# A change to a kernel

A Trainium2 kernel in raw Bass. Each change is traced through the code before it is run; then its result is given, and at the end why.

## The inputs

From the reference program:

~~~python
kernel_name = 'mk_perceiver_d1_seqx_r2_7116a6'
~~~

The reference program's inputs, by name, type and shape:

~~~text
x: float32 [1, 512, 512]
ctx_1024: float32 [1, 8192, 512]
L0_xattn_gamma_x: float32 [512]
L0_xattn_beta_x: float32 [512]
L0_xattn_gamma_l: float32 [512]
L0_xattn_beta_l: float32 [512]
L0_xattn_Wq: float32 [512, 512]
L0_xattn_Wkv: float32 [512, 1024]
L0_xattn_Wo: float32 [512, 512]
L0_attn_Wq: float32 [8, 512, 512]
L0_attn_bq: float32 [8, 512]
L0_attn_Wk: float32 [8, 512, 512]
L0_attn_bk: float32 [8, 512]
L0_attn_Wv: float32 [8, 512, 512]
L0_attn_bv: float32 [8, 512]
L0_attn_Wo: float32 [8, 512, 512]
L0_attn_bo: float32 [8, 512]
L0_attn_ln1_s: float32 [8, 512]
L0_attn_ln1_b: float32 [8, 512]
L0_attn_Wf1: float32 [8, 512, 2048]
L0_attn_bf1: float32 [8, 2048]
L0_attn_Wf2: float32 [8, 2048, 512]
L0_attn_bf2: float32 [8, 512]
L0_attn_ln2_s: float32 [8, 512]
L0_attn_ln2_b: float32 [8, 512]
L0_ffn_controller: float32 [512, 16, 4]
L0_ffn_f1: float32 [512, 16, 4, 64]
L0_ffn_f2: float32 [16, 4, 64, 512]
L0_ffn_bias: float32 [16, 4, 64]
~~~

## The kernel

This version passes the check below. Parts that the changes do not touch are left out, as marked.

~~~python
from contextlib import ExitStack
import numpy as np
import concourse.bass as bass
from concourse import mybir
F32 = mybir.dt.float32
F16 = mybir.dt.float16
BF16 = mybir.dt.bfloat16
ALU = mybir.AluOpType
ACT = mybir.ActivationFunctionType
AX_X = mybir.AxisListType.X
P = 128
TOK = 512
D = 512
TT = TOK // P
CH = D // P
HD = 64
PAIRS = D // (2 * HD)
CTX = 8192
BLK = 512
CTX_BLOCKS = CTX // BLK
KB = CTX_BLOCKS + TOK // BLK
# ... lines 22 to 27 left out
XWO = 3
# ... lines 29 to 32 left out
PIECES = 4 * STAGES
# ... lines 34 to 44 left out
def rows(w, first, count):
    return w[:, first:first + count].rearrange("p a n -> p (a n)").bitcast(F32)
def product3(pe, out, lhs, rhs, first, last, **kw):
    (lh, ll), (rh, rl) = lhs, rhs
    pe.matmul(out, lh, rh, start=first, stop=False, **kw)
    pe.matmul(out, lh, rl, start=False, stop=False, **kw)
    return pe.matmul(out, ll, rh, start=False, stop=last, **kw)
def latents_phase(k):
    nc = k.nc
    sems = []
    with ExitStack() as ctx:
        def sb(name, shape, dt):
            return ctx.enter_context(nc.sbuf_tensor(name, shape, dt))
# ... lines 58 to 77 left out
        tp = [ctx.enter_context(nc.psum_tensor(f"tp{i}", [P, TOK], F32)) for i in range(2)]
        mm = [ctx.enter_context(nc.psum_tensor(f"mm{i}", [P, 512], F32)) for i in range(4)]
# ... lines 80 to 91 left out
        with nc.Block() as block:
            @block.sync
            def _(sp):
# ... lines 95 to 104 left out
                for rows, tile in km_rows(0):
                    sp.dma_start(k.km[1][rows, :], kt_hi[tile[0], tile[1], :]).then_inc(km_in, 16)
# ... lines 107 to 117 left out
            def _(pool):
                g = nc.gpsimd
                g.memset(k.ident[:], 0.0).then_inc(zeroed, 1)
# ... lines 121 to 132 left out
            def _(dve):
# ... lines 134 to 171 left out
                for p in range(PAIRS):
                    dve.wait_ge(mm_ready, p + 1)
                    dve.wait_ge(hi_copied, 4 * (p + 1))
                    for s in range(2):
                        rows = slice(HD * s, HD * (s + 1))
# ... lines 177 to 196 left out
                for n in range(2):
                    v.tensor_copy(k.bias_cols[:, n * CH:(n + 1) * CH],
                                  tp[n][:].rearrange("p (c n) -> p c n", n=P)[:, :, 0]).then_inc(cols_copied, 1)
            @block.scalar
            def _(act):
# ... lines 202 to 215 left out
                for p in range(PAIRS):
                    act.wait_ge(mm_ready, PAIRS + p + 1)
                    a.activation(kt_hi[:, p, :], mm[p % 4][:], ACT.Copy).then_inc(hi_copied, 1)
                    act.wait_ge(w_scaled, p + 1)
                    a.activation(k.wg_hi[:, p, :], wkv_g[:, p, :], ACT.Copy).then_inc(wg_hi_done, 1)
                for n in range(2):
                    act.wait_ge(mm_ready, 2 * PAIRS + n + 1)
                    a.activation(k.kv_bias[:, n * D:(n + 1) * D], mm[n][:], ACT.Copy).then_inc(bias_copied, 1)
            @block.tensor
            def _(pe):
                t_ = nc.tensor
# ... lines 227 to 257 left out
                for t in range(TT):
# ... lines 259 to 262 left out
                    for c in range(CH):
                        rows = slice(t * P, (t + 1) * P)
# ... lines 265 to 273 left out
def context_phase(k):
    nc = k.nc
    with ExitStack() as ctx:
        def sb(name, shape, dt):
            return ctx.enter_context(nc.sbuf_tensor(name, shape, dt))
        def sem(name):
            return ctx.enter_context(nc.semaphore(name))
        def pb(name, shape, dt):
            return ctx.enter_context(nc.psum_tensor(name, shape, dt))
# ... lines 283 to 292 left out
        tp = [pb(f"c_tp{n}", [P, BLK], F32) for n in range(2)]
# ... lines 294 to 308 left out
        units, w_in, w_hi, w_lo = (nc.alloc_semaphore(n) for n in ("c_units", "c_w_in", "c_w_hi", "c_w_lo"))
        k.spare_semaphores += [units, w_in, w_hi, w_lo]
# ... lines 311 to 344 left out
        with nc.Block() as block:
            @block.sync
            def _(sp):
# ... lines 348 to 359 left out
                def body(i, u):
# ... lines 361 to 380 left out
                    if not before_end(i, u, 1):
                        sp.wait_ge(w_lo, 4 * EARLY_CHUNKS)
# ... lines 383 to 396 left out
                    if u == 0 and 1 <= i <= EARLY_CHUNKS:
                        if i > 1:
                            sp.wait_ge(w_lo, 4 * (i - 1))
# ... lines 400 to 406 left out
            def _(pool):
# ... lines 408 to 412 left out
                def body(i, u):
# ... lines 414 to 432 left out
                    if has_pieces(i, u):
                        for n in range(4):
                            pool.wait_ge(w_hi, 4 * i + n - 3)
                            g.tensor_tensor(lo_pieces[:, piece_at(i, n), :], k.res[:, n:n + 1, :],
                                            hi_pieces[:, piece_at(i, n), :], ALU.subtract).then_inc(w_lo, 1)
                over_blocks(pool, body)
            @block.vector
            def _(dve):
# ... lines 441 to 462 left out
                def low(i, u, c):
                    b = 2 * i + u
                    dve.wait_ge(xt_hi_done, CH * b + c + 1)
                    v.tensor_tensor(xt_lo[u][:, c, :], tp[c % 2][:], xt_hi[u][:, c, :],
                                    ALU.subtract).then_inc(xt_lo_done, 1)
# ... lines 468 to 484 left out
                for c in range(CH):
                    low(0, 0, c)
                norm_stats(0, 1)
                def body(i, u):
# ... lines 489 to 491 left out
                    if isinstance(i, int) and (i, u) == (HALF_BLOCKS - 1, 1):
                        dve.wait_ge(w_lo, 4 * EARLY_CHUNKS)
# ... lines 494 to 496 left out
                    def late_max(j):
                        if late:
                            unit_max(earlier_units(b) + TT + j, column(j, KB + b - 1 if late[1] else b))
# ... lines 500 to 502 left out
                    if before_end(i, u, 1):
                        low(*after(i, u, 1), 0)
                        low(*after(i, u, 1), 1)
# ... lines 506 to 509 left out
                    if before_end(i, u, 1):
                        low(*after(i, u, 1), 2)
                    late_max(2)
                    if before_end(i, u, 1):
                        low(*after(i, u, 1), 3)
# ... lines 515 to 517 left out
            def _(act):
                a = nc.scalar
                def high(i, u, c):
                    b = 2 * i + u
                    act.wait_ge(tp_ready, CH * b + c + 1)
                    a.activation(xt_hi[u][:, c, :], tp[c % 2][:], ACT.Copy).then_inc(xt_hi_done, 1)
# ... lines 524 to 538 left out
                def body(i, u):
# ... lines 540 to 556 left out
                    if has_pieces(i, u):
                        act.wait_ge(w_in, 16 * i)
                        for n in range(4):
                            a.activation(hi_pieces[:, piece_at(i, n), :], k.res[:, n:n + 1, :], ACT.Copy).then_inc(w_hi, 1)
                over_blocks(act, body)
            @block.tensor
            def _(pe):
                t_ = nc.tensor
                def transposes(i, u, c):
# ... lines 566 to 570 left out
                    for t in range(SUB):
                        m = t_.transpose(tp[c % 2][:, t * P:(t + 1) * P], xn[:, t, c * P:(c + 1) * P], k.ident[:])
                    m.then_inc(tp_ready, 1)
                def keys(i, u, tile):
# ... lines 575 to 578 left out
                    cols = slice(tile * P, (tile + 1) * P)
                    for c in range(CH):
                        m = product3(t_, pj[tile][:], (k.wg_hi[:, c, cols], k.wg_lo[:, c, cols]),
                                     (xt_hi[u][:, c, :], xt_lo[u][:, c, :]), c == 0, c == CH - 1)
                    m.then_inc(k_ready, 1)
                def values(i, u, t):
                    pe.wait_ge(k_mult, 8 * (2 * i + u) + 2 * t + 2)
                    rows_ = slice(t * P, (t + 1) * P)
                    for c in range(CH):
                        m = product3(t_, pj[t][:], (xt_hi[u][:, c, rows_], xt_lo[u][:, c, rows_]),
                                     (k.wg_hi[:, c, D:], k.wg_lo[:, c, D:]), c == 0, c == CH - 1)
                    m.then_inc(v_ready, 1)
                def unit_max(index, pair, slot, j, loads):
# ... lines 592 to 595 left out
                    for s in range(2):
                        part = slice(s * HD, (s + 1) * HD)
                        m = t_.matmul(mx[:, s, :], k.q_hi[part, 2 * pair + s, j * P:(j + 1) * P], km[slot][part, :],
# ... lines 599 to 633 left out
def attention_phase(k):
    nc = k.nc
    STEPS = KB * SUB
    P_BUFS = 4
    CUT = [1024 - P] * (PAIRS - 1) + [TOK]
    FIRST_PIECE = KB - PIECES
    TURN = KB - 2
    with ExitStack() as ctx:
        def sb(name, shape, dt):
            return ctx.enter_context(nc.sbuf_tensor(name, shape, dt))
        def sem(name):
            return ctx.enter_context(nc.semaphore(name))
        def pb(name, shape, dt):
            return ctx.enter_context(nc.psum_tensor(name, shape, dt))
        ka, kh, k_loaded, km = k.ka, k.kh, k.k_loaded, k.km
        vb = [sb(f"vb{n}", [P, SUB, P], F32) for n in range(2)]
        probs = [w[:].rearrange("p c n -> p (c n)").bitcast(F32) for w in (k.xt_hi, k.xt_lo, k.f_hi, k.f_lo)]
        sums = [rows(k.h_lo, 8, 4), slots(k.wt_lo, 0, 1, F32, 2 * TOK)[:, 0]]
        rmax = sb("rmax", [P, UNITS], F32)
        rneg = sb("rneg", [P, UNITS], F32)
        zero = sb("zero", [P, P], F16)
        o_sum, o_raw = (slots(w, 1, 2, F32, D) for w in (k.wt_hi, k.wt_lo))
        o_inv, o_t = rows(k.h_lo, 12, 2), rows(k.h_lo, 14, 2)
        sc = [pb(f"sc{n}", [P, 2 * TOK], F32) for n in range(2)]
        mx = pb("mx", [P, 2, BLK], F32)
        pv = pb("pv", [P, TOK], F32)
        side = pb("side", [P, TOK], F32)
        v_loaded = [sem(f"a_v_loaded{n}") for n in range(2)]
        m_loaded = [sem(f"m_loaded{n}") for n in range(2)]
        consts = sem("a_consts")
        scores_ready, exp_done, pv_done = (sem(n) for n in ("scores_ready", "exp_done", "pv_done"))
        mx_ready, mx_done, rmax_done, rneg_done, rows_ready, rows_done = (sem(n) for n in (
            "mx_ready", "mx_done", "rmax_done", "rneg_done", "rows_ready", "rows_done"))
# ... lines 667 to 670 left out
        oh_done, ol_done = sem("oh_done"), sem("ol_done")
        w_staged, w_hi, w_lo = sem("a_w_staged"), sem("a_w_hi"), sem("a_w_lo")
        hi_pieces, lo_pieces, staged_pieces = (w[:].rearrange("p a c n -> p (a c) n") for w in (k.wt_hi, k.wt_lo, k.stage))
# ... lines 674 to 677 left out
        def max_memory(x):
            if isinstance(x, int) and x < 2:
                return x
            return 2 if isinstance(x, int) and x == KB - 1 else x + 1
        def max_column(q, x):
            return KB + x if q % 2 and isinstance(x, int) and x < 2 else x
        with nc.Block() as block:
            @block.sync
            def _(sp):
                def load_v(p, b, n):
                    sp.dma_start(vb[n][:], k.values[p * KB + b]).then_inc(v_loaded[n], 16)
# ... lines 689 to 693 left out
                def two_on(p, b):
                    return (p, b + 2) if not isinstance(b, int) or b + 2 < KB else (p + 1, b + 2 - KB)
                def block_done(p, b, n):
                    g = p * KB + b
# ... lines 698 to 717 left out
                assert KB % 2 and PAIRS == 4
                for p in range(PAIRS):
                    for b in range(2):
                        block_done(p, b, (p * KB + b) % 2)
                    load_weights(p, 2)
                    with sp.Fori(1, (KB - 5) // 2) as i:
                        for u in range(2):
                            block_done(p, 2 * i + u, (p * KB + u) % 2)
                    load_weights(p + 1, 0)
                    for b in range(KB - 5, KB):
                        block_done(p, b, (p * KB + b) % 2)
                        if b == KB - 3:
                            load_weights(p + 1, 1)
            @block.gpsimd
            def _(pool):
# ... lines 733 to 735 left out
                for p in range(PAIRS):
                    if p >= 2:
                        pool.wait_ge(sums_ready, p - 1)
                    mine = slice(0, CUT[p])
# ... lines 740 to 742 left out
                    with pool.Fori(0, KB) as b:
# ... lines 744 to 750 left out
            def _(dve):
                v = nc.vector
                maxima = k.pmax[:].rearrange("p (s q) b -> p s (q b)", s=2)
                def tile_max(p, b, j):
                    q, x = max_block(p, b)
                    if q < PAIRS:
                        dve.wait_ge(mx_ready, TT * (p * KB + b) + j + 1)
                        v.tensor_reduce(maxima[:, :, bass.ds(j * MAX_COLS + max_column(q, x), 1)], mx[:], AX_X, ALU.max)\
                            .then_inc(mx_done, 1)
                def pair_max(p):
                    if p:
                        dve.wait_ge(mx_done, 1 + TT * (KB * p - 2))
                        dve.wait_ge(rneg_done, p)
                    first = 2 * (p % 2)
                    v.tensor_reduce(rmax[:], k.pmax[:, :, first:first + KB], AX_X, ALU.max).then_inc(rmax_done, 1)
                def row_sum(p, b, j):
                    step = p * STEPS + SUB * b + j
                    mine = slice(CUT[p], 2 * TOK)
# ... lines 769 to 773 left out
                def weight_low(p, b):
                    n = b - FIRST_PIECE - 1
                    dve.wait_ge(w_hi, n + 1)
                    at = bass.ds(4 * XWO + n, 1)
                    v.tensor_tensor(lo_pieces[:, at, :], staged_pieces[:, bass.ds(n, 1), :],
                                    hi_pieces[:, at, :], ALU.subtract).then_inc(w_lo, 1)
                def block_work(p, b, piece):
                    for j in range(SUB):
                        tile_max(p, b, j)
                        row_sum(p, b, j)
                        if piece and j == 1:
                            weight_low(p, b)
                def out_scale(p, half, total, raw):
                    part = slice(half * TOK // 2, (half + 1) * TOK // 2)
                    v.reciprocal(o_inv[:, part], total[:, part]).then_inc(out_inv, 1)
                    dve.wait_ge(out_inv, 2 * p + half + 1)
                    if p and not half:
                        dve.wait_ge(oh_done, p)
                        dve.wait_ge(ol_done, p)
                    v.tensor_tensor(o_t[:, part], raw[:, part], o_inv[:, part], ALU.mult).then_inc(out_scaled, 1)
                def out_low(p):
                    dve.wait_ge(oh_done, p + 1)
                    v.scalar_tensor_tensor(out=k.o_lo[:, p, :], in0=o_t, scalar=k.bias_cols[:, CH + p:CH + p + 1],
                                           in1=k.o_hi[:, p, :], op0=ALU.add, op1=ALU.subtract).then_inc(ol_done, 1)
# ... lines 798 to 800 left out
                for p in range(PAIRS):
                    if p >= 2:
                        dve.wait_ge(sums_ready, p - 1)
                    v.memset(sums[p % 2][:, CUT[p]:2 * TOK], 0.0).then_inc(dve_cleared, 1)
                    dve.wait_ge(dve_cleared, p + 1)
                    if p == PAIRS - 1:
# ... lines 807 to 813 stand in the diff
                                dve.wait_ge(sums_copied, n + 1)
                                if n and not half:
                                    out_low(n - 1)
# ... lines 817 to 823 stand in the diff
                    pair_max(p + 1)
                    for b in range(TURN, KB):
                        block_work(p, b, False)
                dve.wait_ge(sums_ready, PAIRS)
                for half in range(2):
                    out_scale(PAIRS - 1, half, side, pv)
                out_low(PAIRS - 1)
            @block.scalar
            def _(act):
# ... lines 833 to 844 left out
                def exponential(p, b, j):
# ... lines 846 to 850 left out
                    a.activation(probs[j][:], sc[j % 2][:], ACT.Exp).then_inc(exp_done, 1)
                def weight_high(p, b):
                    n = b - FIRST_PIECE
                    a.activation(hi_pieces[:, bass.ds(4 * XWO + n, 1), :],
                                 staged_pieces[:, bass.ds(n, 1), :], ACT.Copy).then_inc(w_hi, 1)
# ... lines 856 to 861 left out
                def out_high(p):
                    act.wait_ge(out_scaled, 2 * (p + 1))
                    a.activation(k.o_hi[:, p, :], o_t, ACT.Identity, bias=k.bias_cols[:, CH + p:CH + p + 1]).then_inc(oh_done, 1)
                negate_maxima(0)
                row_maxima(0)
                for p in range(PAIRS):
# ... lines 868 to 874 left out
                    if p == PAIRS - 1:
                        for b in range(2, KB):
                            if b == FIRST_PIECE:
# ... lines 878 to 882 left out
                            if b >= FIRST_PIECE:
# ... lines 884 to 888 left out
                    for b in range(TURN, KB):
# ... lines 890 to 895 left out
            def _(pe):
                t_ = nc.tensor
                def slot_and_loads(p, b, i):
                    return (p * KB + b) % 2, (p * KB + b) // 2 + i + 1
                def tile_max(p, b, i, j):
# ... lines 901 to 906 left out
                    pe.wait_ge(mx_done, TT * (p * KB + b + 2 * i) + j + 1)
                    for s in range(2):
                        rows = slice(s * HD, (s + 1) * HD)
                        m = t_.matmul(mx[:, s, :], k.q_hi[rows, 2 * q + s, j * P:(j + 1) * P], km[slot][rows, :],
                                      start=True, stop=True)
                    m.then_inc(mx_ready, 1)
                def scores(p, b, i, j):
# ... lines 914 to 918 left out
                    for s in range(2):
                        out, cols = sc[j % 2][:, s * TOK:(s + 1) * TOK], slice(j * P, (j + 1) * P)
                        t_.matmul(out, ka[slot][:, s, cols], k.q_hi[:, 2 * p + s, :], start=True, stop=False)
                        m = t_.matmul(out, kh[slot][0:HD + 1, s, cols], k.q_lo[:, 2 * p + s, :], start=False, stop=True)
                    m.then_inc(scores_ready, 1)
                def weigh(p, b, i, j, last):
# ... lines 925 to 929 left out
                    for s in range(2):
                        rows = slice(s * HD, (s + 1) * HD)
                        m = t_.matmul(pv[rows, :], vb[slot][:, j, rows], probs[j][:, s * TOK:(s + 1) * TOK],
                                      start=False, stop=last)
                    m.then_inc(pv_done, 1)
                def rows_of_maxima(p):
# ... lines 936 to 938 left out
                    for s in range(2):
                        for q in range(TT):
                            unit = s * TT + q
                            m = t_.matmul(side[s * HD:s * HD + 1, q * P:(q + 1) * P], rneg[:, unit:unit + 1],
                                          k.ident[:], start=True, stop=True)
                    m.then_inc(rows_ready, 1)
                def row_sums(p):
# ... lines 946 to 948 left out
                    for s in range(2):
                        m = t_.matmul(side[s * HD:(s + 1) * HD, :], k.ones[:, 0:HD],
                                      sums[p % 2][:, s * TOK:(s + 1) * TOK], start=True, stop=True)
                    m.then_inc(sums_ready, 1)
                def block_steps(p, b, i=0):
                    last = isinstance(i, int) and b == KB - 1
                    for j in range(0, SUB, 2):
                        for n in range(2):
                            if j + 2 < SUB:
                                scores(p, b, i, j + 2 + n)
                            elif not last:
                                scores(p, b + 1, i, n)
                            elif p + 1 < PAIRS:
                                if n == 0:
                                    pe.wait_ge(rows_done, 2 * (p + 2))
                                scores(p + 1, 0, 0, n)
                        if isinstance(i, int) and b == 0 and j == 0:
                            if p:
                                pe.wait_ge(pv_copied, p)
                            t_.matmul(pv[:], zero[:], k.q_hi[:, 0, :], start=True, stop=False)
# ... lines 969 to 976 left out
                for n in range(2):
                    scores(0, 0, 0, n)
                for p in range(PAIRS):
                    block_steps(p, 0)
                    if p:
                        row_sums(p - 1)
                    with pe.Fori(0, (KB - 3) // 2) as i:
                        for u in range(2):
                            block_steps(p, 1 + u, i)
                    block_steps(p, KB - 2)
# ... lines 987 to 993 stand in the diff
EPS_LAYER = 1e-6
EPS_Z = 1e-6
HALF = TOK // 2
NQ = FF // D
K_, Q_, V_ = 0, 1, 2
# ... lines 999 to 1001 left out
VALUE_PARTS = [(at, slice(0, TOK)) for at in range(CH - 1)] + [(CH - 1, slice(0, HALF)), (CH - 1, slice(HALF, TOK))]
# ... lines 1003 to 1006 left out
def layers_phase(k):
    nc = k.nc
    with ExitStack() as ctx:
        def sb(name, shape, dt):
            return ctx.enter_context(nc.sbuf_tensor(name, shape, dt))
        def sem(name):
            return ctx.enter_context(nc.semaphore(name))
        def pb(name, shape, dt):
            return ctx.enter_context(nc.psum_tensor(name, shape, dt))
        wt_hi, wt_lo = k.wt_hi, k.wt_lo
        stage = [k.stage[:, n] for n in range(STAGES)]
        xt_hi, xt_lo = k.xt_hi, k.xt_lo
        h_hi = sb("h_hi", [P, FT, TOK], F16)
        h_lo = k.h_lo
# ... lines 1021 to 1024 left out
        val_hi = h_lo[:, 0:4, :].bitcast(F16)
        val_lo = h_lo[:, 4:8, :]
        relu_t = [h_lo[:, 8 + 2 * n:10 + 2 * n, :].rearrange("p a n -> p (a n)").bitcast(F32) for n in range(2)]
        kv_prod = h_lo[:, 12:14, :].rearrange("p a n -> p (a n)").bitcast(F32)
# ... lines 1029 to 1033 left out
        vec_rows = sb("vec_rows", [P, 2, P], F32)
        cols = sb("cols", [P, LAYERS, COLS], F32)
        cur = sb("cur", [P, COLS], F32)
        stats = sb("l_stats", [P, TT, 6], F32)
        mv = sb("l_mv", [P, TT, 2], F32)
        var_eps = sb("l_var_eps", [P, TT], F32)
        rstd = sb("l_rstd", [P, TT], F32)
        ks = sb("ks", [P, CH], F32)
        ks_eps = sb("ks_eps", [P, CH], F32)
        ks_neg = sb("ks_neg", [P, CH], F32)
        ks_neg_inv = sb("ks_neg_inv", [P, CH], F32)
        kv = sb("kv", [P, CH], F32)
        kv_neg = sb("kv_neg", [P, CH], F32)
        mm = [pb(f"l_mm{n}", [P, D], F32) for n in range(4)]
        tok = [pb(f"l_tok{n}", [P, D], F32) for n in range(2)]
        tp = [pb(f"l_tp{n}", [P, CH, P], F32) for n in range(2)]
        def flat(b):
            return b[:].rearrange("p a n -> p (a n)") if b in tp else b[:]
        group_bank = mm + [tok[0], tok[1], tp[0], mm[0]] + [mm[1], mm[2], mm[3], mm[0]]
        attn_out = [tp[n][:].rearrange("p c n -> p (c n)") for n in range(2)] + [t[:] for t in tok]
        staged = [sem(f"staged{n}") for n in range(STAGES)]
        vec_in, zeroed, cols_ready, cols_done, cur_done = (sem(n) for n in (
            "l_vec_in", "l_zeroed", "cols_ready", "cols_done", "cur_done"))
        bc_attn_in, bc_ff_in = sem("bc_attn_in"), sem("bc_ff_in")
        w_hi, w_lo_dve, w_lo_pool = sem("w_hi"), sem("w_lo_dve"), sem("w_lo_pool")
# ... lines 1059 to 1069 left out
        final_added, projected, stream_added = sem("final_added"), sem("projected"), sem("stream_added")
# ... lines 1071 to 1077 left out
        def stream_event(t):
            return norm_event(LAYERS - 1, TT + t) + 1
        def over_layers(eng, body):
            with eng.Fori(0, LAYERS - 1) as l:
                body(l)
            body(LAYERS - 1)
# ... lines 1084 to 1096 left out
        with nc.Block() as block:
            @block.sync
            def _(sp):
                for n, (b, rows) in enumerate(((k.bk, 0), (k.bq, 32), (k.bv, 64))):
                    sp.dma_start(vec_rows[rows:rows + 32, 0, :],
                                 b.rearrange("l (c p) -> (l c) p", p=P)).then_inc(vec_in, 16)
                sp.dma_start(vec_rows[:, 1, :], k.bf1.rearrange("l (c p) -> (l c) p", p=P)).then_inc(vec_in, 16)
# ... lines 1104 to 1126 left out
                for m in range(2):
                    sp.wait_ge(w_lo_dve, 32 * LAYERS + 4 * (9 + m - 3))
                    rows = k.ef2[m * D:(m + 1) * D, :].rearrange("(c p) n -> p c n", p=P)
                    sp.dma_start(stage[m], rows).then_inc(ahead, 16)
                sp.wait_ge(ahead, 32)
            @block.gpsimd
            def _(pool):
                g = nc.gpsimd
                g.memset(vec_rows[96:128, 0, :], 0.0).then_inc(zeroed, 1)
# ... lines 1136 to 1142 left out
                def body(l):
                    def f2_low(c):
                        for n in range(4):
                            pool.wait_ge(w_hi, 32 + 48 * l + 4 * c + n + 1)
                            g.tensor_tensor(wt_lo[:, c, n, :], stage[stage_of(c)][:, n, :], wt_hi[:, c, n, :],
# ... lines 1148 to 1163 left out
            def _(dve):
                v = nc.vector
                def weight_low(done, slot, st, n):
                    dve.wait_ge(w_hi, done)
                    v.tensor_tensor(wt_lo[:, slot, n, :], stage[st][:, n, :], wt_hi[:, slot, n, :],
                                    ALU.subtract).then_inc(w_lo_dve, 1)
                def low(m, t):
                    dve.wait_ge(xt_hi_done, m + 1)
                    v.tensor_tensor(xt_lo[:, :, t * P:(t + 1) * P], tp[t % 2][:], xt_hi[:, :, t * P:(t + 1) * P],
                                    ALU.subtract).then_inc(xt_lo_done, 1)
# ... lines 1174 to 1212 left out
                def stream_stats(t):
                    dve.wait_ge(projected, t + 1)
                    v.tensor_tensor(k.x_sb[:, t, :], k.x_sb[:, t, :], mm[t][:], ALU.add).then_inc(stream_added, 1)
                    dve.wait_ge(stream_added, t + 1)
                    tile_stats(t, t, k.x_sb[:, t, :], EPS_OUTER)
                def stream_norm(t):
                    dve.wait_ge(rstd_done, t + 1)
                    v.tensor_scalar(res[:, t, :], k.x_sb[:, t, :], mv[:, t, 0:1], rstd[:, t:t + 1],
                                    ALU.subtract, ALU.mult).then_inc(normed, 1)
# ... lines 1222 to 1226 left out
                                    ALU.subtract, ALU.mult).then_inc(normed, 1)
                def row_low(t):
                    dve.wait_ge(row_hi_done, t + 1)
                    v.tensor_tensor(k.f_lo[:, t, :], res[:, t, :], k.f_hi[:, t, :], ALU.subtract).then_inc(row_lo_done, 1)
                stream_stats(0)
                stream_stats(1)
# ... lines 1233 to 1253 stand in the diff
                v.tensor_copy(cur[:], cols[:, 0, :]).then_inc(cur_done, 1)
                def body(l):
                    last = is_last(l)
                    m0 = TT + 2 * TT * l
                    dve.wait_ge(cur_done, l + 1)
# ... lines 1259 to 1284 left out
                    def value_full(n):
                        at, toks = VALUE_PARTS[n]
                        v.tensor_scalar(qry_t[:, at, toks], qry_t[:, at, toks], -1.0, kv_neg[:, at:at + 1],
                                        ALU.add, ALU.mult).then_inc(val_done, 1)
                    def value_low(n):
                        at, toks = VALUE_PARTS[n]
                        dve.wait_ge(val_hi_done, PARTS * l + n + 1)
                        v.tensor_tensor(val_lo[:, at, toks], qry_t[:, at, toks], val_hi[:, at, toks],
                                        ALU.subtract).then_inc(val_lo_done, 1)
                    low(m0 - 1, TT - 1)
# ... lines 1295 to 1324 left out
                    low(m0 + 0, 0)
# ... lines 1326 to 1328 left out
                    low(m0 + 1, 1)
# ... lines 1330 to 1335 left out
                    low(m0 + 2, 2)
                    low(m0 + 3, 3)
                    for quarter in range(8):
                        half, q = quarter // 4, quarter % 4
                        dve.wait_ge(h_hi_done, 8 * l + quarter + 1)
                        v.tensor_tensor(h_lo[:, 4 * q:4 * q + 4, half * HALF:(half + 1) * HALF], hf[quarter % 2],
                                        h_hi[:, 4 * q:4 * q + 4, half * HALF:(half + 1) * HALF],
                                        ALU.subtract).then_inc(h_lo_done, 1)
                        for n in range(2):
                            piece = 2 * quarter + n
                            weight_low(32 + 48 * l + 16 + piece + 1, KQVO + piece // 4, stage_of(KQVO + piece // 4), piece % 4)
                    dve.wait_ge(bc_ff_in, 48 * l + 48)
                    for t in range(TT):
                        for n in range(4):
                            weight_low(32 + 48 * l + 32 + 4 * t + n + 1, F1 + t, stage_of(F1 + t), n)
                        if t:
                            low(m0 + TT + t - 1, t - 1)
                        if t and last:
                            row_low(t - 1)
                        tile_bias(l, TT + t, tok[t % 2][:], bc_ff)
# ... lines 1356 to 1371 left out
            def _(act):
                a = nc.scalar
                def weight_high(slot, st, n):
                    a.activation(wt_hi[:, slot, n, :], stage[st][:, n, :], ACT.Copy).then_inc(w_hi, 1)
                def high(m, t):
                    act.wait_ge(tp_ready, m + 1)
                    a.activation(xt_hi[:, :, t * P:(t + 1) * P], tp[t % 2][:], ACT.Copy).then_inc(xt_hi_done, 1)
                def row_high(t):
                    act.wait_ge(normed, stream_event(t) + 1)
                    act.wait_ge(h_lo_done, 8 * LAYERS)
# ... lines 1382 to 1387 left out
                act.sem_inc(w_hi, 32)
                act.sem_inc(f1_gelu, 4)
                def body(l):
# ... lines 1391 to 1412 left out
                    def value_high(n):
                        at, toks = VALUE_PARTS[n]
                        act.wait_ge(val_done, PARTS * l + n + 1)
                        a.activation(val_hi[:, at, toks], qry_t[:, at, toks], ACT.Copy).then_inc(val_hi_done, 1)
# ... lines 1417 to 1449 left out
                    def hidden(j):
                        quarter, f = j // 4, j % FT
# ... lines 1452 to 1454 left out
                        a.activation(hf[quarter % 2][:, f % 4, :], mm[j % 4][:, 0:HALF], ACT.Gelu_apprx_tanh,
# ... lines 1456 to 1484 left out
            def _(pe):
                t_ = nc.tensor
                def transposes(m, t, event=None):
                    pe.wait_ge(normed, (m if event is None else event) + 1)
                    if not (isinstance(m, int) and m < 2):
                        pe.wait_ge(xt_lo_done, m - 1)
                    for c in range(CH):
                        x = t_.transpose(tp[t % 2][:, c, :], res[:, t, c * P:(c + 1) * P], k.ident[:])
# ... lines 1493 to 1507 stand in the diff
                    last = is_last(l)
                    m0 = TT + 2 * TT * l
                    def project(out, chunk, at, first, count, ready=None):
                        toks, cols_ = slice(first * P, (first + count) * P), slice(at * P, (at + 1) * P)
                        base = first % 2 if chunk >= F1 else first
                        out = flat(out)[:, base * P:(base + count) * P]
                        for c in range(CH):
                            x = product3(t_, out, (wt_hi[:, chunk, c, cols_], wt_lo[:, chunk, c, cols_]),
                                         (xt_hi[:, c, toks], xt_lo[:, c, toks]), c == 0, c == CH - 1)
                        if ready is not None:
                            x.then_inc(ready, 1)
# ... lines 1519 to 1521 left out
                    for at in range(CH):
                        if at == CH - 1:
                            transposes(m0 - 1, TT - 1)
                        project(group_bank[at], KQVO + K_, at, 0, TT - 1)
                    pe.wait_ge(xt_lo_done, m0)
                    for at in range(CH):
                        project(group_bank[at], KQVO + K_, at, TT - 1, 1, proj_ready)
                    pe.wait_ge(tok_biased, 2 * TT * l + 2)
                    for i in range(CH, GROUPS_LAYER):
# ... lines 1531 to 1533 left out
                        project(group_bank[i], KQVO + i // CH, i % CH, 0, TT, proj_ready)
                    def attention_out(t, c):
                        rows = slice(t * P, (t + 1) * P)
                        x = product3(t_, attn_out[t], (val_hi[:, c, rows], val_lo[:, c, rows]),
                                     (wt_hi[:, KQVO + 3, c, :], wt_lo[:, KQVO + 3, c, :]), c == 0, c == CH - 1)
# ... lines 1539 to 1555 left out
                    for f in range(4):
                        if f == 2:
                            transposes(m0 + 1, 1)
                        project(mm[f], F1, f, 0, 1)
                    pe.wait_ge(xt_lo_done, m0 + 2)
                    for f in range(4):
                        project(mm[f], F1, f, 1, 1, f1_ready)
                    for j in range(4, 32):
                        half, f = j // FT, j % FT
# ... lines 1565 to 1568 left out
                        if j == FT:
                            pe.wait_ge(xt_lo_done, m0 + 4)
                        pe.wait_ge(f1_gelu, 32 * l + j + 1)
                        project(mm[j % 4], F1 + f // 4, f % 4, 2 * half, 2, f1_ready)
                    pe.wait_ge(w_lo_pool, 16 * l + 16)
                    for t in range(TT):
                        rows = slice(t * P, (t + 1) * P)
                        pe.wait_ge(tok_biased, 2 * TT * l + TT + t + 1)
                        pe.wait_ge(h_lo_done, 8 * l + (4 if t < 2 else 8))
                        for f in range(FT):
                            if f == 10 and t:
                                transposes(m0 + TT + t - 1, t - 1, stream_event(t - 1) if last else None)
                            x = product3(t_, tok[t % 2][:], (h_hi[:, f, rows], h_lo[:, f, rows]),
                                         (wt_hi[:, F2 + f // 4, f % 4, :], wt_lo[:, F2 + f // 4, f % 4, :]),
                                         f == 0, f == FT - 1)
# ... lines 1584 to 1587 left out
GROUPS = TOK // NE
# ... lines 1589 to 1592 left out
def expert_phase(k):
# ... lines 1594 to 1597 left out
    with ExitStack() as ctx:
        def sb(name, shape, dt):
            return ctx.enter_context(nc.sbuf_tensor(name, shape, dt))
        def sem(name):
            return ctx.enter_context(nc.semaphore(name))
        def pb(name, shape, dt):
            return ctx.enter_context(nc.psum_tensor(name, shape, dt))
        wt_hi, wt_lo, f = k.wt_hi, k.wt_lo, k.res
# ... lines 1606 to 1618 left out
        pick_t = sb("pick_t", [EX, TOK], F16)
# ... lines 1620 to 1623 left out
        back_early = f[:].rearrange("p t d -> p (t d)").bitcast(F16).rearrange("p (q t) -> p q t", t=TOK)
        back_late = sel_hi[:, 0:2].rearrange("p c e t s g -> p (c e t s g)").rearrange("p (q t) -> p q t", t=TOK)
# ... lines 1626 to 1630 left out
        work = [pb(f"e_work{n}", [P, D], F32) for n in range(4)]
        outs = [pb(f"e_out{n}", [P, D], F32) for n in range(TT)]
# ... lines 1633 to 1652 left out
        w_hi, w_lo = sem("e_w_hi"), sem("e_w_lo")
        def slot(m):
            return F2 + m if m < 4 else KQVO + m - 4
        def tokens(part):
            return slice(0, EARLY_TOK) if part == 0 else slice(EARLY_TOK, TOK)
        with nc.Block() as block:
            @block.sync
            def _(sp):
                for m in range(2):
                    sp.sem_inc(staged[m], 16)
                for m in range(2, 8):
                    sp.wait_ge(w_lo, 4 * (m - 1))
                    rows = k.ef2[m * D:(m + 1) * D, :].rearrange("(c p) n -> p c n", p=P)
                    sp.dma_start(stage[m % 2], rows).then_inc(staged[m % 2], 16)
# ... lines 1667 to 1672 left out
            def _(pool):
# ... lines 1674 to 1677 left out
                def weight_low(m):
                    pool.wait_ge(staged[m % 2], 16 * (m // 2 + 1))
                    for n in range(4):
                        pool.wait_ge(w_hi, 4 * m + n + 1)
                        g.tensor_tensor(wt_lo[:, slot(m), n, :], stage[m % 2][:, n, :], wt_hi[:, slot(m), n, :],
                                        ALU.subtract).then_inc(w_lo, 1)
# ... lines 1684 to 1700 left out
                for m in range(8):
                    weight_low(m)
            @block.vector
            def _(dve):
# ... lines 1705 to 1717 left out
                def picks(part):
                    toks = tokens(part)
# ... lines 1720 to 1766 left out
            def _(act):
                a = nc.scalar
                def weight_high(m):
# ... lines 1770 to 1772 left out
                    for n in range(4):
                        a.activation(wt_hi[:, slot(m), n, :], stage[m % 2][:, n, :], ACT.Copy).then_inc(w_hi, 1)
                def pick_copy(part):
                    act.wait_ge(pick_ready, part + 1)
                    tiles = slice(0, LATE) if part == 0 else slice(LATE, TT)
# ... lines 1778 to 1818 left out
            def _(pe):
                t_ = nc.tensor
                def logits_of(part):
                    for c in range(CH):
                        x = product3(t_, logit_bank[0:EX, tokens(part)], (ctl_hi[:, c, :], ctl_lo[:, c, :]),
                                     (ft_hi[:, c, tokens(part)], ft_lo[:, c, tokens(part)]), c == 0, c == CH - 1)
                    x.then_inc(logits_ready, 1)
                def pick_transposes(part):
                    pe.wait_ge(pick_done, part + 1)
                    banks = pick_bank[:].bitcast(F16)
                    for t in range(LATE) if part == 0 else (LATE,):
                        x = t_.transpose(banks[:, t * EX:(t + 1) * EX], pick_t[:, t * P:(t + 1) * P], k.ident16[0:EX, 0:EX])
                    x.then_inc(pick_ready, 1)
                def select(t):
# ... lines 1833 to 1835 left out
                    for c in range(CH):
# ... lines 1837 to 1841 left out
                        t_.matmul(out, f_hi[:, t, c * P:(c + 1) * P], rhs, start=True, stop=False)
                        t_.matmul(out, f_lo[:, t, c * P:(c + 1) * P], rhs, start=False, stop=True).then_inc(sel_ready, 1)
                def back_transposes(n):
# ... lines 1845 to 1849 left out
                    for h in range(2):
                        for t in range(TT):
                            q = 2 * n + h
                            x = t_.transpose(out[:, h * TOK + t * P:h * TOK + (t + 1) * P],
# ... lines 1854 to 1856 left out
                t_.transpose(bias_bank[:, 0:EP], k.bias_rows[:], k.ident[0:EP, 0:EP]).then_inc(bias_ready, 1)
# ... lines 1858 to 1860 left out
                for c in range(CH):
                    x = t_.transpose(tp_bank[:, c * P:(c + 1) * P], f[:, LATE, c * P:(c + 1) * P], k.ident[:])
# ... lines 1863 to 1871 left out
                for b in range(BLOCKS_OF_PAIRS):
                    if b >= 2:
                        pe.wait_ge(inner_biased, b - 1)
                    for q in range(8 * b, 8 * b + 8):
# ... lines 1876 to 1878 left out
                        cols_ = slice((q % 4) * P, (q % 4 + 1) * P)
                        for c in range(CH):
                            x = product3(t_, out, (wt_hi[:, KQVO + q // 4, c, cols_], wt_lo[:, KQVO + q // 4, c, cols_]),
# ... lines 1882 to 1887 left out
                def expert_out(q):
                    if q % 4 == 0:
                        pe.wait_ge(in_lo_done, q // 4 + 1)
                    if q % 2 == 0:
                        pe.wait_ge(w_lo, 4 * (q // 2 + 1))
                    if q >= 2:
                        pe.wait_ge(it_lo_done, q - 1)
                    for half in range(2):
                        pair = 2 * q + half
                        m, n = slot(pair // 4), pair % 4
                        for a in range(2):
                            rows, cols_ = slice(64 * a + 32 * half, 64 * a + 32 * half + 32), slice(32 * a, 32 * a + 32)
                            x = product3(t_, work[q % 2][rows, :], (in_hi[:, pair, cols_], in_lo[:, pair, cols_]),
                                         (wt_hi[:, m, n, :], wt_lo[:, m, n, :]), True, True,
                                         tile_position=(0, rows.start))
                    x.then_inc(inter_ready, 1)
                def give_back(q):
                    pe.wait_ge(it_lo_done, q + 1)
                    for part, it in enumerate((it_hi[q % 2], it_lo[q % 2])):
                        for turn in range(2):
                            for a in range(2):
                                t = 2 * a + turn
                                rows = slice(64 * a, 64 * a + 64)
                                x = t_.matmul(outs[t][:], back(q)[rows, t * P:(t + 1) * P], it[rows, :],
# ... lines 1912 to 1920 left out
def perceiver_kernel(nc, args, out):
# ... lines 1922 to 1931 left out
    k.wq_l, k.bq, k.wk, k.bk, k.wv, k.bv, k.wo, k.bo = (a[n] for n in ("Wq", "bq", "Wk", "bk", "Wv", "bv", "Wo", "bo"))
# ... lines 1933 to 1939 left out
    k.keys = nc.dram_tensor("keys", (PAIRS // 2 * KB, 4, 2, HD, BLK), F16, kind="Internal").ap()
    k.values = nc.dram_tensor("values", (BLOCKS, P, SUB, P), F32, kind="Internal").ap()
    keys_v = k.keys.rearrange("(g b) h l (s f) n -> l b g s h f n", b=KB, s=2)
# ... lines 1943 to 1945 left out
    k.heads = lambda p, b: k.keys[p // 2 * KB + b, 2 * (p % 2):2 * (p % 2) + 2]
# ... lines 1947 to 1952 left out
    with ExitStack() as ctx:
        def sb(name, shape, dt):
            return ctx.enter_context(nc.sbuf_tensor(name, shape, dt))
        k.x_sb = sb("x_sb", [P, TT, D], F32)
        k.ident = sb("ident", [P, P], F32)
# ... lines 1958 to 1961 left out
        k.wt_hi = sb("wt_hi", [P, CHUNKS, 4, D], F16)
        k.wt_lo = sb("wt_lo", [P, CHUNKS, 4, D], BF16)
        k.stage = sb("stage", [P, STAGES, 4, D], F32)
        k.xt_hi, k.f_hi = (sb(n, [P, CH, TOK], F16) for n in ("xt_hi", "f_hi"))
        k.xt_lo, k.f_lo = (sb(n, [P, CH, TOK], BF16) for n in ("xt_lo", "f_lo"))
        k.cst = sb("cst", [P, C_COLS], F32)
        k.ctl = sb("ctl", [P, CH, EX], F32)
        k.bias_rows = sb("bias_rows", [EP, P], F32)
        k.c_in = ctx.enter_context(nc.semaphore("e_c_in"))
        with nc.sbuf_tensor("h_lo", [P, FT, TOK], BF16) as k.h_lo, ExitStack() as xattn:
            def xsb(name, shape, dt):
                return xattn.enter_context(nc.sbuf_tensor(name, shape, dt))
            k.o_hi, k.o_lo = k.h_lo[:, 0:PAIRS].bitcast(F16), k.h_lo[:, PAIRS:2 * PAIRS]
            k.q_hi = xsb("q_hi", [P, 2 * PAIRS, TOK], F16)
            k.q_lo = xsb("q_lo", [HD + 1, 2 * PAIRS, TOK], F16)
            k.wg_hi, k.wg_lo = slots(k.wt_hi, 0, 2, F16, 2 * D), slots(k.wt_lo, 0, 2, BF16, 2 * D)
            k.kt = [k.wt_hi[:, 4 - 2 * u:6 - 2 * u] for u in range(2)]
            k.bias_cols = xsb("kv_bias_cols", [P, 2 * CH], F32)
            k.ka = [k.res[:, n].bitcast(F16).rearrange("p (s n) -> p s n", s=2) for n in range(2)]
            k.kh = [k.res[:, 2 + n].bitcast(F16).rearrange("p (s n) -> p s n", s=2) for n in range(2)]
            k.stored = [xattn.enter_context(nc.semaphore(f"c_stored{n}")) for n in range(2)]
            k.k_loaded = [xattn.enter_context(nc.semaphore(f"k_loaded{n}")) for n in range(2)]
            k.km = [xsb(f"km{n}", [P, BLK], F16) for n in range(4)]
            k.pmax = xsb("pmax", [P, UNITS, MAX_COLS], F32)
            k.kv_bias = slots(k.wt_lo, 8, 1, F32, 2 * D)[:, 0]
            latents_phase(k)
            context_phase(k)
            attention_phase(k)
            xattn.close()
            layers_phase(k)
        expert_phase(k)
_INS = ["x", "ctx_1024", "L0_xattn_gamma_x", "L0_xattn_beta_x", "L0_xattn_gamma_l", "L0_xattn_beta_l",
        "L0_xattn_Wq", "L0_xattn_Wkv", "L0_xattn_Wo",
        "L0_attn_Wq", "L0_attn_bq", "L0_attn_Wk", "L0_attn_bk", "L0_attn_Wv", "L0_attn_bv", "L0_attn_Wo",
        "L0_attn_bo", "L0_attn_ln1_s", "L0_attn_ln1_b", "L0_attn_Wf1", "L0_attn_bf1", "L0_attn_Wf2",
        "L0_attn_bf2", "L0_attn_ln2_s", "L0_attn_ln2_b",
# ... lines 1998 to 2015 left out
def kernel(**inputs):
# ... lines 2017 to 2028 left out
    out = nc.dram_tensor("out_0", (1, TOK, D), _mybir.dt.float32, kind="ExternalOutput").ap()
# ... lines 2030 to 2032 left out
~~~

## The check

Each version is built for the chip and then run in the instruction-level simulator with its race detector on. The run must end, and the outputs must be finite and agree with the reference within bounds. A version can fail by a data race, a semaphore race, a deadlock, NaN or inf, wrong values, a read of memory that it has not written, or a refusal by the build. The simulator fills memory that was never written with NaN and refuses most reads of bytes that still belong to an earlier tile. The race detector takes semaphore waits and drains, with what follows from them, as order. Queue order serves between TensorE's matmuls and transposes, except in the row-tile case below; on another engine it does not order a compute instruction's write after an earlier compute instruction's read, whatever the distance. It also counts as data races, when nothing orders them, two engines on one PSUM bank and 32-partition quadrant, reads included; two matmuls from different row tiles of one tiling mode into one bank and quadrant; and two Pool instructions in which different Q7 cores both read or both write the same 16 partitions, the cores being counted from each operand's start partition. A wait on an engine's compute instruction covers its earlier compute instructions. Most reads of SBUF or PSUM bytes last written under another tensor's name are refused, padding included.

## Change 1, to the kernel above

~~~diff
--- before.py
+++ after.py
@@ -807,7 +807,7 @@
                         for b in range(KB):
                             if b == FIRST_PIECE + 1:
                                 dve.wait_ge(w_staged, 16 * STAGES)
-                            block_work(p, b, b > FIRST_PIECE)
+                            block_work(p, b, FIRST_PIECE < b < KB - 1)
                             if b < 2 * p:
                                 n, half = b // 2, b % 2
                                 dve.wait_ge(pv_copied, n + 1)
@@ -817,7 +817,8 @@
                                 out_scale(n, half, o_sum[:, n, :], o_raw[:, n, :])
                             if b == 2 * p:
                                 out_low(p - 1)
-                        weight_low(p, KB)
+                        for b in range(KB - 1, KB + 1):
+                            weight_low(p, b)
                         continue
                     with dve.Fori(0, TURN) as b:
                         block_work(p, b, False)
@@ -987,7 +988,20 @@
                     if p + 1 < PAIRS:
                         rows_of_maxima(p + 1)
                     block_steps(p, KB - 1)
+                def project(t, c):
+                    toks = slice(t * P, (t + 1) * P)
+                    product3(t_, sc[t // 2][:, t % 2 * TOK:(t % 2 + 1) * TOK], (k.o_hi[:, c, toks], k.o_lo[:, c, toks]),
+                             (k.wt_hi[:, XWO, c, :], k.wt_lo[:, XWO, c, :]), c == 0, False)
+                pe.wait_ge(oh_done, PAIRS - 1)
+                pe.wait_ge(ol_done, PAIRS - 1)
+                pe.wait_ge(w_hi, 4)
+                pe.wait_ge(w_lo, 4)
+                for c in range(2):
+                    project(0, c)
                 row_sums(PAIRS - 1)
+                for t in range(TT):
+                    for c in range(0 if t else 2, PAIRS - 1):
+                        project(t, c)
 LAYERS = 8
 FF = 2048
 FT = FF // P
@@ -1233,21 +1247,22 @@
                 stream_norm(0)
                 stream_stats(2)
                 stream_norm(1)
+                low(0, 0)
+                stream_norm(2)
+                low(1, 1)
+                low(2, 2)
                 stream_stats(3)
-                stream_norm(2)
                 dve.wait_ge(cols_ready, 1)
-                kq = tp[0][:, 0, 0:64].rearrange("p (a l c) -> p l a c", a=2, l=LAYERS)
-                bv = tp[0][:, 0, 64:96].rearrange("p (l c) -> p l c", l=LAYERS)
+                kq = tok[0][:, 0:64].rearrange("p (a l c) -> p l a c", a=2, l=LAYERS)
+                bv = tok[0][:, 64:96].rearrange("p (l c) -> p l c", l=LAYERS)
                 two = cols[:, :, NEG:NEG + 8].rearrange("p l (a c) -> p l a c", a=2)
                 plus = cols[:, :, PLUS:PLUS + 8].rearrange("p l (a c) -> p l a c", a=2)
                 v.tensor_scalar(two, kq, -1.0, None, ALU.mult).then_inc(cols_done, 1)
                 v.tensor_scalar(plus, kq, 1.0, None, ALU.add).then_inc(cols_done, 1)
                 v.tensor_copy(cols[:, :, BV:BV + 4], bv).then_inc(cols_done, 1)
                 v.tensor_copy(cols[:, :, BF1:BF1 + FT],
-                              tp[1][:, 0, :].rearrange("p (l c) -> p l c", l=LAYERS)).then_inc(cols_done, 1)
+                              tok[1][:, 0:P].rearrange("p (l c) -> p l c", l=LAYERS)).then_inc(cols_done, 1)
                 stream_norm(3)
-                for t in range(TT - 1):
-                    low(t, t)
                 dve.sem_inc(w_lo_dve, 32)
                 dve.wait_ge(cols_done, 4)
                 dve.sem_inc(tok_biased, 2)
@@ -1493,15 +1508,13 @@
                     x.then_inc(tp_ready, 1)
                 for t in range(TT):
                     rows = slice(t * P, (t + 1) * P)
-                    for c in range(PAIRS):
-                        x = product3(t_, mm[t][:], (k.o_hi[:, c, rows], k.o_lo[:, c, rows]),
-                                     (wt_hi[:, XWO, c, :], wt_lo[:, XWO, c, :]), c == 0, c == PAIRS - 1)
-                    x.then_inc(projected, 1)
+                    c = PAIRS - 1
+                    product3(t_, mm[t][:], (k.o_hi[:, c, rows], k.o_lo[:, c, rows]),
+                             (wt_hi[:, XWO, c, :], wt_lo[:, XWO, c, :]), False, True).then_inc(projected, 1)
                 pe.wait_ge(vec_in, 64)
                 pe.wait_ge(zeroed, 1)
-                t_.transpose(tp[0][:, 0, :], vec_rows[:, 0, :], k.ident[:])
-                t_.transpose(tp[1][:, 0, :], vec_rows[:, 1, :], k.ident[:]).then_inc(cols_ready, 1)
-                pe.wait_ge(cols_done, 4)
+                t_.transpose(tok[0][:, 0:P], vec_rows[:, 0, :], k.ident[:])
+                t_.transpose(tok[1][:, 0:P], vec_rows[:, 1, :], k.ident[:]).then_inc(cols_ready, 1)
                 for t in range(TT - 1):
                     transposes(t, t)
                 def body(l):
~~~

### Trace

1. Hunks in order.
 - Attention DVE, p = 3: `weight_low` is no longer called inside `block_work` at b = KB-1.
 - The tail becomes `for b in range(KB - 1, KB + 1): weight_low(p, b)`.
 - Attention PE: after the last block, `project` does three quarters of the output projection into `sc`. It waits on `oh_done`, `ol_done`, `w_hi` and `w_lo`.
 - Layers DVE: `low(0..2)` moves ahead of `stream_stats(3)`, and the column reads move from `tp` to `tok`.
 - Layers PE: only c = 3 is added into `mm[t]`, with first=False. The vector transposes go to `tok`, and `pe.wait_ge(cols_done, 4)` is removed.

2. Counts of `weight_low`. KB = 16 + 1 = 17 and n = b - FIRST_PIECE - 1. Before, the loop served b = FIRST_PIECE+1..16 and the tail served b = 17. Now the loop stops at 15 and the tail serves 16 and 17. The last n is 17 - (17 - PIECES) - 1 = PIECES - 1 both times, so every piece is still made once and in the same order. `dve.wait_ge(w_staged, 16 * STAGES)` still precedes the first one. The ACT side makes n = 0..PIECES-1 over b = FIRST_PIECE..16 without needing the DVE tail. Closed.

3. Do the operands of the early `project` exist? The weights are chunk XWO = 3, c = 0..2, written as pieces `4 * XWO + n`, n = 0..3, under `k.wt_hi` and `k.wt_lo`. `w_hi` and `w_lo` count one per piece, so a value of 4 covers n = 3. `o_hi[:, c]` and `o_lo[:, c]` for c = 0, 1, 2 are covered by `oh_done` 3 and `ol_done` 3. The concurrent `out_high(3)` and `out_low(3)` write row 3 only, which `project` does not read.

4. Can those waits hang? `out_low(p - 1)` at b = 6 brings `ol_done` to 3 inside the DVE's last pair. It needs `oh_done`, which needs both `out_scale` halves of n = 2, at b = 4 and 5. Those come from results of the earlier pairs. `w_lo` 4 comes from loop trips, or from the tail at the latest, and neither depends on the final `row_sums`. The DVE's `dve.wait_ge(sums_ready, PAIRS)` comes after both. No cycle appears.

5. Is `sc` free? ACT's last reads of it are the exponentials of b = 16, j = 0..3, alternating `sc[0]` and `sc[1]`. `weigh` for j = 3 consumes `probs[3]`, which that last exponential writes. The wait lines 925-929 are left out, but that consumption requires the last `exp_done`, and it covers ACT's earlier instructions. `project` follows in PE order. `out_scale(3)` reads `side` and `pv`, different tensors from `sc`, so no bank is shared.

6. Does the partial sum survive into the next phase? Attention allocates `sc` 2+2 banks, `mx` 2, `pv` 1 and `side` 1: 8 banks in all. Layers allocates `mm` 4, `tok` 2 and `tp` 2. With allocation in order from the start, `mm[t]` is bank t, which is half t % 2 of `sc[t // 2]`. That is the slice `project` uses. If the builder placed tensors otherwise, the sums would be wrong; nothing printed suggests that it does.

7. Bits. At c == 0 the first matmul has start=True over 128 partitions and 512 columns, and the rest accumulate. By the Trainium skill, a matmul without first_mm adds where the written bit is set, and the bits belong to physical PSUM, so tensors aliasing a bank share them. Each t has its own bank, so no other group's start clears it. `row_sums` between the projects starts in `side`. In layers no PE instruction with start touches `mm` before c = 3, and the new transposes land in `tok`. The leftover stop=False carries no meaning in the hardware, where the skill gives last_mm no observable effect.

8. Is the accumulation a refused read under another name? The matmul's output is a write under `mm`, and the adding happens in PSUM. TensorE has no PSUM read port by the skill. `stream_stats` reads `mm[t]` only after `projected`, when all 512 columns were last written as `mm`. Whether the checker counts the accumulated destination as a read is not printed. This is the main residual risk, of type G.

9. Shapes on `tok`. `tok[0][:, 0:64]` splits as a = 2, l = 8, c = 4; columns 64:96 split as 8 × 4; `tok[1][:, 0:P]` splits as 8 × 16. All agree with `cols`. The transposes write fp32 from fp32, and the reads wait on `cols_ready`.

10. The removed `cols_done` wait protected `tp` from the next transposes, and the columns are no longer there. Who protects `tok`? Its next writer is group_bank[4] = `tok[0]`, after `pe.wait_ge(tok_biased, 2 * TT * l + 2)`, which is 2 at l = 0. DVE gives that 2 by `dve.sem_inc(tok_biased, 2)` only after `dve.wait_ge(cols_done, 4)`. This closes it.

11. `mm` reuse by the K projections. Transposes 0..2 wait up to `normed` 3, which follows the `stream_added` waits for t = 0..2. For `mm[3]`, `transposes(m0 - 1, TT - 1)` waits for `normed` 4 before group 3 is written, hence after `stream_stats(3)`. Ordered.

12. Does the new DVE order deadlock? `low(0, 0)` needs `xt_hi_done` 1, thus tp_ready 1, thus `normed` 1: already issued. `low(1, 1)` needs `normed` 2. `low(2, 2)` needs transposes(2), with `normed` 3 (`stream_norm(2)` is two lines earlier) and `xt_lo_done` 1 (`low(0, 0)` is earlier still). None needs `stream_stats(3)` through PE. If ACT made all four `rstd` before its first `high`, `low(0, 0)` would block tile 3 and hang. The producer of `rstd_done` and ACT's opening lines are left out, so that order cannot be asserted.

13. `tp` reuse: transposes(2) waits on `xt_lo_done` 1 and transposes(3) on 2, both following the ACT read and the DVE read of the same bank. No collision arises.

14. Weighing: no printed line yields a race, a hang or a wrong sum. The riskiest new access is the c = 3 accumulation into `mm[t]` over data written as `sc`. It is closed by the matching bank order and by reads only after `projected`. The unseen `rstd` order is the second risk. A pass is forecast.

Verdict before the run: it passes the check (chance of passing: 64 in 100).

### Result

The version read memory that it had not written, or went out of bounds.

~~~text
RuntimeError: Attempt to read data for psum tensor l_mm0 (id: 19) accessed memory that's potentially conflicting with
  - sc0 (line 647, 
~~~

## Trying a fix

Step 8 of the trace raised the question of this fault and left it open as the main residual risk. The refused read is the c = 3 accumulation into `l_mm0`; `sc0` holds the c = 0..2 sums, and line 647 is the `return` of attention's `pb`, which allocated it. `l_mm1` to `l_mm3` have the same fault.

~~~diff
--- before.py
+++ after.py
@@ -655,5 +655,5 @@
         o_sum, o_raw = (slots(w, 1, 2, F32, D) for w in (k.wt_hi, k.wt_lo))
         o_inv, o_t = rows(k.h_lo, 12, 2), rows(k.h_lo, 14, 2)
-        sc = [pb(f"sc{n}", [P, 2 * TOK], F32) for n in range(2)]
+        sc = k.sc
         mx = pb("mx", [P, 2, BLK], F32)
         pv = pb("pv", [P, TOK], F32)
@@ -1059,9 +1059,9 @@
         kv = sb("kv", [P, CH], F32)
         kv_neg = sb("kv_neg", [P, CH], F32)
-        mm = [pb(f"l_mm{n}", [P, D], F32) for n in range(4)]
+        mm = [k.sc[n // 2][:, n % 2 * D:(n % 2 + 1) * D] for n in range(4)]
         tok = [pb(f"l_tok{n}", [P, D], F32) for n in range(2)]
         tp = [pb(f"l_tp{n}", [P, CH, P], F32) for n in range(2)]
         def flat(b):
-            return b[:].rearrange("p a n -> p (a n)") if b in tp else b[:]
+            return b[:].rearrange("p a n -> p (a n)") if any(b is x for x in tp) else b[:]
         group_bank = mm + [tok[0], tok[1], tp[0], mm[0]] + [mm[1], mm[2], mm[3], mm[0]]
         attn_out = [tp[n][:].rearrange("p c n -> p (c n)") for n in range(2)] + [t[:] for t in tok]
@@ -2000,7 +2000,9 @@
             latents_phase(k)
             context_phase(k)
-            attention_phase(k)
-            xattn.close()
-            layers_phase(k)
+            with ExitStack() as banks:
+                k.sc = [banks.enter_context(nc.psum_tensor(f"sc{n}", [P, 2 * TOK], F32)) for n in range(2)]
+                attention_phase(k)
+                xattn.close()
+                layers_phase(k)
         expert_phase(k)
 _INS = ["x", "ctx_1024", "L0_xattn_gamma_x", "L0_xattn_beta_x", "L0_xattn_gamma_l", "L0_xattn_beta_l",
~~~

One pair of `sc` tensors now spans both phases, and `mm` is four one-bank views of it, so c = 3 accumulates under the same name. Each phase still has 8 banks, and `sc` is released before `expert_phase`. The identity test in `flat` avoids comparing a view with a tensor. Left-out uses of `mm` and the unseen ACT order before `low(0, 0)` remain risks, but a pass is likelier. Chance of passing: 77 in 100.

The patched version passed the check.

The run confirms that one allocation under one name removes the refusal and that the unseen `rstd_done` order does not hang; it was not run on a chip. With matching banks the matmuls do what they did before, so the patch only quiets the check and removes no fault that a chip would meet. What it adds is that the bank match no longer rests on two allocations coinciding. No order is added and no overlap given up.

## Why change 1 failed

The rule that decides is the check's: most reads of SBUF or PSUM bytes last written under another tensor's name are refused. The run's message names a read of `l_mm0` over bytes of `sc0`, and the first access to `l_mm0` is the c = 3 accumulation, so a matmul without start counts as reading its destination where it adds. Before the change, each `mm[t]` group started with `c == 0` and read no old bytes.

The Trainium skill's page on PSUM says the written bits belong to physical PSUM and that aliasing tensors share them. With `mm[t]` on the matching bank, a chip would add correctly; only the checker objects. This was not run on a chip.

The trace in hindsight. Step 8 raised the right question and leaned the wrong way: "The matmul's output is a write under `mm`, and the adding happens in PSUM." It argued from TensorE having no PSUM read port, which does not settle what the checker counts as a read, and it left that point open as the main residual risk. Both allocations and the flag `False` at c = 3 were printed, so the change of name under an open accumulation could be seen; that the checker counts the accumulation as a read is shown by the message.

Step 8's support, that `stream_stats` reads `mm[t]` after all columns were written as `mm`, looked at the later reader and not at the accumulation before it. Step 6 compared banks but not names. Step 14 then called this access closed by "the matching bank order" and by the later reads, although step 8 had left it open; that step is false. Step 12's possible hang over `rstd_done` did not occur in the patched version, whose run ended with the same order of `stream_norm` and `low`.

To carry over. When a PSUM accumulation group is split across two phases or two allocations, check that the matmuls without start address the same tensor that the starting matmul wrote; under this check an accumulation reads its destination, and a matching bank under a new name is refused.
